# A change to a kernel

A Trainium2 kernel in raw Bass. Each change is traced through the code before it is run; then its result is given, and at the end why.

## The inputs

The reference program's inputs, by name, type and shape:

~~~text
x: float32 [2, 2048, 512]
ctx_1024: float32 [2, 128, 512]
mask_BxSxS2_ik1: int32 [2, 2048, 128]
L0_xattn_Wq: float32 [512, 1024]
L0_xattn_bq: float32 [1024]
L0_xattn_Wk: float32 [512, 1024]
L0_xattn_bk: float32 [1024]
L0_xattn_Wv: float32 [512, 1024]
L0_xattn_bv: float32 [1024]
L0_xattn_Wo: float32 [1024, 512]
L0_xattn_bo: float32 [512]
L0_xattn_gamma: float32 [512]
L0_xattn_beta: float32 [512]
L1_xattn_Wq: float32 [512, 512]
L1_xattn_Wk: float32 [512, 512]
L1_xattn_Wv: float32 [512, 512]
L1_xattn_Wo: float32 [512, 512]
L1_xattn_bo: float32 [512]
L1_xattn_ln_gamma: float32 [512]
L1_xattn_ln_beta: float32 [512]
~~~

## The kernel

This version passes the check below. Parts that the changes do not touch are left out, as marked.

~~~python
import math
from contextlib import ExitStack
import numpy as np
import concourse.bass as bass
from concourse import mybir
P = 128
B, S, D, KEYS = 2, 2048, 512, 128
H0, DK0 = 16, 64
H1, DK1 = 16, 32
E0, E1 = H0 * DK0, H1 * DK1
QB = 512
NB = B * S // QB
NBB = NB // B
QT = QB // P
KC = D // P
C0, C1 = E0 // P, E1 // P
HC0, HC1 = P // DK0, P // DK1
G = 4
HG = H0 // G
LN_EPS = 1e-5
SUM_EPS = 1e-15
SCALE1 = 1.0 / math.sqrt(DK1)
HEADROOM = 40.0
TW = C0 * P
def cross_attention_program(nc, x_t, x_n, mask_t, ctx_t, wq0, wk0, wv0, wo0, wq1, wk1, wv1, wo1,
# ... lines 26 to 28 left out
    ALU, ACT, AX = mybir.AluOpType, mybir.ActivationFunctionType, mybir.AxisListType
    u_dram = nc.dram_tensor("u_dram", [NB, QT, P, TW], f32, kind="Internal").ap()
    sums_dram = nc.dram_tensor("sums_dram", [NB, H0, QB], f32, kind="Internal").ap()
    r_dram = nc.dram_tensor("r_dram", [NB, QT, H0, P], f32, kind="Internal").ap()
    xb_dram = nc.dram_tensor("xb_dram", [NB, QT, P, D], f32, kind="Internal").ap()
    with ExitStack() as ctx:
        def sb(stack, name, shape, dt=f32):
            return stack.enter_context(nc.sbuf_tensor(name, shape, dt))
        def sem(name):
            return ctx.enter_context(nc.semaphore(name))
        regions, t = [], {}
        def region(kib, *layouts):
            for layout in layouts:
                with ExitStack() as stack:
                    layout(stack)
            sb(ctx, f"region{len(regions)}", [P, kib * 256])
            regions.append(kib)
        def put(stack, names, shape, dt=f32):
            for name in names.split():
                t[name] = sb(stack, name, shape, dt)
        def skip(stack, kib):
            sb(stack, f"skip{len(regions)}_{len(t)}_{kib}", [P, kib * 256])
        def named(names):
            return (t[name] for name in names.split())
# ... lines 53 to 86 left out
        region(8, lambda k: put(k, "x_raw", [P, KC, QB]), lambda k: put(k, "z0", [P, QT, D]))
        region(32, lambda k: (put(k, "wk1_sb wv1_sb", [P, KC, E1]), put(k, "xn", [P, QT, D]),
                              put(k, "mask_raw", [P, QB], i32), put(k, "mask_f", [P, QB]),
                              put(k, "sums_out", [P, QB]), put(k, "den", [P, NB // 2, P])),
               lambda k: put(k, "bv_sb", [P, E0]),
               lambda k: (put(k, "wq1_hi wq1_lo", [P, KC, E1], f32r), put(k, "wo1_hi wo1_lo", [P, C1, D], f32r)))
        region(4, lambda k: put(k, "ctx_sb", [P, KC, B * KEYS]), lambda k: put(k, "den1", [P, QB]))
        region(2, lambda k: put(k, "bo0_b", [P, D]), lambda k: put(k, "be1_b", [P, D]))
        k1_hi, k1_lo, v1, ctx_sb, summer, hs1, ident = named("k1_hi k1_lo v1 ctx_sb summer hs1 ident")
        g0_b, bb1_b, g1_b, be1_b, g0_col, b0_col, bq_sb, bk_sb, bq1_sb = named(
            "g0_b bb1_b g1_b be1_b g0_col b0_col bq_sb bk_sb bq1_sb")
        maxes, mx1, sh1, m_all, tile_mx, top, neg_mx, eps, m_eps, low_rows, top1 = named(
            "maxes mx1 sh1 m_all tile_mx top neg_mx eps m_eps low_rows top1")
        st0, st1, mv0, mv1, vs0, vs1, rs0, rs1, nu0, nu1, nm0, nm1, mhalf = named(
            "st0 st1 mv0 mv1 vs0 vs1 rs0 rs1 nu0 nu1 nm0 nm1 mhalf")
        wq0_hi, wq0_lo, wo0_hi, wo0_lo, scores, wk0_sb, wv0_sb = named(
            "wq0_hi wq0_lo wo0_hi wo0_lo scores wk0_sb wv0_sb")
        a1_hi, a1_lo, a1_raw, r1_hi, r1_split, s_stage = named("a1_hi a1_lo a1_raw r1_hi r1_split s_stage")
        q0_hi, q0_lo, yt_hi, yt_lo, q1_hi, q1_lo, r_first = named(
            "q0_hi q0_lo yt_hi yt_lo q1_hi q1_lo r_first")
        k0_hi, k0_lo, x_hi, x_lo, a_lo, a_hi, a_raw, wo_stage = named(
            "k0_hi k0_lo x_hi x_lo a_lo a_hi a_raw wo_stage")
        v0, u_out, w_stage, resid, z1, r_bc, x_raw, z0 = named("v0 u_out w_stage resid z1 r_bc x_raw z0")
        wk1_sb, wv1_sb, xn, mask_raw, mask_f, sums_out, den, bv_sb = named(
            "wk1_sb wv1_sb xn mask_raw mask_f sums_out den bv_sb")
        wq1_hi, wq1_lo, wo1_hi, wo1_lo, bo0_b, den1 = named("wq1_hi wq1_lo wo1_hi wo1_lo bo0_b den1")
        beta0_b, sel1_raw = w_stage[:, 0:D], w_stage[:, D:D + C1 * P]
        bank = [ctx.enter_context(nc.psum_tensor(f"bank{n}", [P, 512], f32)) for n in range(8)]
        A_BANKS, L0_BANKS = [bank[1], bank[0]], [bank[0], *bank[2:5]]
        U_BANKS, SUM_BANK = bank[5:7], bank[7]
        MAX_BANK, K1_BANKS = bank[2], [bank[1], bank[0], *bank[3:5]]
        Z_BANKS, TQ_BANKS, L_BANKS = bank[0:2], bank[2:4], bank[4:8]
        SUM1_BANK = TQ_BANKS[1]
        MAX1_BANKS = [Z_BANKS[0], Z_BANKS[1], Z_BANKS[1], L_BANKS[0]]
        def max1_bank(i, c):
            return Z_BANKS[0] if i == NB - 1 and c == C1 - 1 else MAX1_BANKS[c]
        LAST_BANKS = [[*TQ_BANKS, *Z_BANKS], [*TQ_BANKS, *L_BANKS[0:2]]]
        def sems(names):
            return (sem(name) for name in names.split())
        k0_loaded = [sem(f"k0_loaded{n}") for n in range(4)]
        v0_loaded, wq0_loaded, kv1_loaded, small_loaded, consts_loaded = sems(
            "v0_loaded wq0_loaded kv1_loaded small_loaded consts_loaded")
        x_loaded, mask_loaded, xn_loaded, xb_stored, u_stored, sums_stored = sems(
            "x_loaded mask_loaded xn_loaded xb_stored u_stored sums_stored")
        wo0_loaded, w1_loaded, den_loaded, r_stored = sems("wo0_loaded w1_loaded den_loaded r_stored")
        first_loaded = [sem(f"first_loaded{n}") for n in range(QT)]
        u_loaded = [sem(f"u_loaded{n}") for n in range(QT)]
        xb_loaded = [sem(f"xb_loaded{n}") for n in range(QT)]
        r_loaded = [sem(f"r_loaded{n}") for n in range(2)]
        sel_loaded, be1_loaded, out_stored = sems("sel_loaded be1_loaded out_stored")
        kv_psum_ready, k_hi_ready, kv_done, wq0_hi_ready, wq0_ready = sems(
            "kv_psum_ready k_hi_ready kv_done wq0_hi_ready wq0_ready")
        kv1_psum_ready, k1_hi_ready, kv1_done = sems("kv1_psum_ready k1_hi_ready kv1_done")
        x_hi_ready, x_ready, mask_ready, xb_ready = sems("x_hi_ready x_ready mask_ready xb_ready")
        q_psum_ready, q_hi_ready, q_ready, logits_ready, masked_ready = sems(
            "q_psum_ready q_hi_ready q_ready logits_ready masked_ready")
        tile_max_ready, max_row_ready, top_ready, all_max_ready, run_max_ready, shift_ready = sems(
            "tile_max_ready max_row_ready top_ready all_max_ready run_max_ready shift_ready")
        exp_ready, probs_ready, u_psum_ready, sums_psum_ready, u_saved = sems(
            "exp_ready probs_ready u_psum_ready sums_psum_ready u_saved")
        m_eps_ready, mhalf_ready, eps_ready, den_ready, rec_ready = sems(
            "m_eps_ready mhalf_ready eps_ready den_ready rec_ready")
        wo0_hi_ready, wo0_ready, w1_hi_ready, w1_ready, bb1_ready, hs_ready, bq1_psum_ready, bq1_ready = sems(
            "wo0_hi_ready wo0_ready w1_hi_ready w1_ready bb1_ready hs_ready bq1_psum_ready bq1_ready")
        attn0_ready, a0_hi_ready, a0_ready, o0_ready = sems("attn0_ready a0_hi_ready a0_ready o0_ready")
        z0_ready, bn0_ready, mv0_ready, var0_ready, nu0_ready, rstd0_ready, nm0_ready, n0_ready = sems(
            "z0_ready bn0_ready mv0_ready var0_ready nu0_ready rstd0_ready nm0_ready n0_ready")
        rg_ready, resid_ready = sems("rg_ready resid_ready")
        yt_psum_ready, yt_hi_ready, yt_ready, q1_psum_ready, q1_hi_ready, q1_ready = sems(
            "yt_psum_ready yt_hi_ready yt_ready q1_psum_ready q1_hi_ready q1_ready")
        logits1_ready, scores1_ready, max_row1_ready, top1_ready, amax1_ready, shift1_ready, probs1_ready = sems(
            "logits1_ready scores1_ready max_row1_ready top1_ready amax1_ready shift1_ready probs1_ready")
        sums1_psum_ready, den1_ready, rec1_ready, r1_hi_ready, r1_ready, bc1_ready, u1_psum_ready, u1_saved = sems(
            "sums1_psum_ready den1_ready rec1_ready r1_hi_ready r1_ready bc1_ready u1_psum_ready u1_saved")
        attn1_ready, a1_hi_ready, a1_ready, o1_ready = sems("attn1_ready a1_hi_ready a1_ready o1_ready")
        z1_ready, bn1_ready, mv1_ready, var1_ready, nu1_ready, rstd1_ready, nm1_ready, n1_ready = sems(
            "z1_ready bn1_ready mv1_ready var1_ready nu1_ready rstd1_ready nm1_ready n1_ready")
        ng1_ready, out_ready, last_ready = sems("ng1_ready out_ready last_ready")
        first_scaled = sem("first_scaled")
        block = ctx.enter_context(nc.Block())
        def heads(c):
            return range(HC1 * c, HC1 * (c + 1))
        def qcols(n):
            return slice(n * P, (n + 1) * P)
        def f(ap):
            return ap.bitcast(f32)
        @block.sync
        def _(sp):
            def chunks(w):
                return w.rearrange("(c p) n -> p c n", p=P)
            def load_x(i):
                if i > 0:
                    sp.wait_ge(x_ready, i)
                sp.dma_start(x_raw[:], x_t[i].rearrange("(c p) n -> p c n", p=P)).then_inc(x_loaded, 16)
            def load_mask(i):
                if i > 0:
                    sp.wait_ge(mask_ready, i)
                sp.dma_start(mask_raw[:], mask_t[i]).then_inc(mask_loaded, 16)
            def load_xn(i):
                if i > 0:
                    sp.wait_ge(xb_stored, 16 * i)
                sp.dma_start(xn[:], x_n[i].rearrange("(t p) n -> p t n", p=P)).then_inc(xn_loaded, 16)
            def store_xb(i):
                sp.wait_ge(xb_ready, i + 1)
                sp.dma_start(xb_dram[i].rearrange("t p n -> p t n"), xn[:]).then_inc(xb_stored, 16)
            def store_u(i):
                sp.wait_ge(u_saved, (C0 + 1) * i + C0)
                sp.dma_start(u_dram[i].rearrange("t p n -> p t n"),
                             u_out[:].rearrange("p t c q -> p t (c q)")).then_inc(u_stored, 16)
            def store_sums(i):
                sp.wait_ge(u_saved, (C0 + 1) * (i + 1))
                for g in range(G):
                    first = C0 * (g % 2) + g // 2
                    sp.dma_start(sums_dram[i, first:first + 2 * HG - 1:2, :],
                                 sums_out[32 * g:32 * g + HG, :]).then_inc(sums_stored, 16)
            def load_den(i):
                sp.wait_ge(sums_stored, 16 * G * (i + 1))
                for n in range(QT):
                    first = 64 * (i % 2) + H0 * n
                    sp.dma_start(den[first:first + H0, i // 2, :],
                                 sums_dram[i, :, qcols(n)]).then_inc(den_loaded, 16)
            def store_r(i):
                half = slice(64 * (i % 2), 64 * (i % 2) + 64)
                sp.dma_start(r_dram[i].rearrange("t r q -> (t r) q"), den[half, i // 2, :]).then_inc(r_stored, 16)
            sp.dma_start(ctx_sb[:], chunks(ctx_t)).then_inc(k0_loaded[0], 16)
            for n in range(4):
                cols = slice(n * E0 // 4, (n + 1) * E0 // 4)
                sp.dma_start(wk0_sb[:, :, cols], chunks(wk0)[:, :, cols]).then_inc(k0_loaded[n], 16)
            for dst, src in ((bk_sb, bk0), (bq_sb, bq0), (summer, sum_sel), (low_rows, low_row)):
                sp.dma_start(dst[:], src).then_inc(small_loaded, 16)
            sp.dma_start(bv_sb[:], bv0.partition_broadcast(P)).then_inc(small_loaded, 16)
            sp.dma_start(w_stage[:].rearrange("p (c n) -> p c n", c=KC), chunks(wq0)).then_inc(wq0_loaded, 16)
            sp.dma_start(wv0_sb[:], chunks(wv0)).then_inc(v0_loaded, 16)
            load_x(0)
            load_mask(0)
            load_xn(0)
            for dst, src in ((bo0_b, bo0), (g0_b, gamma0), (bb1_b, bo1), (g1_b, gamma1)):
                sp.dma_start(dst[:], src.partition_broadcast(P)).then_inc(consts_loaded, 16)
            for dst, src in ((ident, identity), (g0_col, gcol0), (b0_col, bcol0)):
                sp.dma_start(dst[:], src).then_inc(consts_loaded, 16)
            sp.wait_ge(wq0_ready, 1)
            sp.dma_start(sel1_raw, head_sel).then_inc(sel_loaded, 16)
            sp.dma_start(beta0_b, beta0.partition_broadcast(P)).then_inc(consts_loaded, 16)
            load_x(1)
            store_xb(0)
            load_xn(1)
            load_mask(1)
            load_x(2)
            sp.wait_ge(kv_done, C0 + B * E0 // 512)
            for dst, src in ((wk1_sb, wk1), (wv1_sb, wv1)):
                sp.dma_start(dst[:], chunks(src)).then_inc(kv1_loaded, 16)
            for i in range(1, NB):
                if i + 2 < NB:
                    load_x(i + 2)
                if i + 1 < NB:
                    load_mask(i + 1)
                if i == NB - 1:
                    sp.wait_ge(q_psum_ready, C0 * NB)
                    sp.dma_start(wo_stage[:].rearrange("p (c n) -> p c n", c=C0), chunks(wo0)).then_inc(wo0_loaded, 16)
                store_u(i - 1)
                store_sums(i - 1)
                store_xb(i)
                if i + 1 < NB:
                    load_xn(i + 1)
                load_den(i - 1)
            def load_u(i, n):
                if i > 0:
                    sp.wait_ge(o0_ready, QT * (i - 1) + n + 1)
                sp.dma_start(a_raw[:, n, :], u_dram[i, n]).then_inc(u_loaded[n], 16)
            def load_r(i, n):
                slot = n % 2
                sp.wait_ge(attn0_ready, QT * i + n - 1)
                for half in range(2):
                    sp.dma_start(r_bc[half * DK0:(half + 1) * DK0, slot, :],
                                 r_dram[i, n, half * C0:(half + 1) * C0, :].rearrange("r q -> (r q)")
                                 .partition_broadcast(DK0)).then_inc(r_loaded[slot], 16)
            def load_xb(i, n):
                if i > 0:
                    sp.wait_ge(yt_psum_ready, QT * (i - 1) + n + 1)
                    sp.wait_ge(rg_ready, 2 * (i - 1) + n // 2 + 1)
                sp.dma_start(z0[:, n, :], xb_dram[i, n]).then_inc(xb_loaded[n], 16)
            def store_out(i):
                sp.wait_ge(out_ready, 2 * (i + 1))
                sp.dma_start(out[i].rearrange("(t p) n -> p t n", p=P), z1[:]).then_inc(out_stored, 16)
            sp.wait_ge(logits_ready, H0 * NB)
            sp.wait_ge(u_stored, 16 * (NB - 1))
            for n in range(QT):
                load_u(0, n)
            sp.wait_ge(rec_ready, 1)
            store_r(0)
            sp.wait_ge(r_stored, 16)
            for n in range(QT):
                for half in range(2):
                    sp.dma_start(r_first[half * DK0:(half + 1) * DK0, n, :],
                                 r_dram[0, n, half * C0:(half + 1) * C0, :].rearrange("r q -> (r q)")
                                 .partition_broadcast(DK0)).then_inc(first_loaded[n], 16)
            sp.wait_ge(x_ready, NB)
            sp.wait_ge(xb_stored, 16 * NB)
            for n in range(QT):
                load_xb(0, n)
            sp.dma_start(be1_b[:], beta1.partition_broadcast(P)).then_inc(be1_loaded, 16)
            sp.wait_ge(u_psum_ready, C0 * NB)
            sp.wait_ge(sums_psum_ready, NB)
            sp.dma_start(s_stage[:, 0:2048].rearrange("p (c n) -> p c n", c=KC), chunks(wq1)).then_inc(w1_loaded, 16)
            sp.dma_start(s_stage[:, 2048:4096].rearrange("p (c n) -> p c n", c=C1), chunks(wo1)).then_inc(w1_loaded, 16)
            store_sums(NB - 1)
            store_u(NB - 1)
            load_den(NB - 1)
            for i in range(1, NB):
                sp.wait_ge(rec_ready, i + 1)
                store_r(i)
            sp.wait_ge(u_stored, 16 * NB)
            sp.wait_ge(r_stored, 16 * NB)
            for i in range(NB + 1):
                more = i + 1 < NB
                if more:
                    for n in (0, 1):
                        load_u(i + 1, n)
                        load_r(i + 1, n)
                if i >= 2:
                    store_out(i - 2)
                if more:
                    for n in (2, 3):
                        load_u(i + 1, n)
                        load_r(i + 1, n)
                    for n in range(QT):
                        load_xb(i + 1, n)
            for n in (1, 0, 2, 3):
                sp.wait_ge(*((out_ready, 2 * (NB - 1) + 1) if n == 0 else (last_ready, n)))
                sp.dma_start(out[NB - 1].rearrange("(t p) n -> p t n", p=P)[:, n, :],
                             z1[:, n, :]).then_inc(out_stored, 16)
            sp.wait_ge(out_stored, 16 * (NB - 1 + QT))
        @block.tensor
        def _(pe):
            def key_product(dst, w, c):
                for k in range(KC):
                    last = nc.tensor.matmul(dst[:, 0:B * KEYS], w[:, k, c * P:(c + 1) * P], ctx_sb[:, k, :],
                                            start=(k == 0), stop=(k == KC - 1))
                return last
            def value_product(dst, w, b, n):
                for k in range(KC):
                    last = nc.tensor.matmul(dst[:], ctx_sb[:, k, b * KEYS:(b + 1) * KEYS],
                                            w[:, k, n * 512:(n + 1) * 512], start=(k == 0), stop=(k == KC - 1))
                return last
            def split_product(dst, lhs, rhs, first, last):
                (lh, ll), (rh, rl) = lhs, rhs
                nc.tensor.matmul(dst, lh, rl, start=first, stop=False)
                nc.tensor.matmul(dst, ll, rh, start=False, stop=False)
                return nc.tensor.matmul(dst, lh, rh, start=False, stop=last)
            def max_row0(i):
                pe.wait_ge(tile_max_ready, i + 1)
                nc.tensor.transpose(MAX_BANK[0:1, 0:P], tile_mx[:], ident[:]).then_inc(max_row_ready, 1)
            def max_spread0(i):
                pe.wait_ge(top_ready, i + 1)
                nc.tensor.matmul(MAX_BANK[:, P:P + 1], top[0:1, :].to_broadcast([1, P]), ident[0:1, 0:1],
                                 start=True, stop=True).then_inc(all_max_ready, 1)
            def queries0(i):
                pe.wait_ge(x_ready, i + 1)
                for c in range(C0):
                    if C0 * i + c >= 2:
                        pe.wait_ge(q_ready, C0 * i + c - 1)
                    if c == 1 and i > 0:
                        pe.wait_ge(masked_ready, H0 * i - HC0)
                    for k in range(KC):
                        cols = slice(c * P, (c + 1) * P)
                        last = split_product(A_BANKS[c % 2][:], (wq0_hi[:, k, cols], wq0_lo[:, k, cols]),
                                             (x_hi[:, k, :], x_lo[:, k, :]), k == 0, k == KC - 1)
# ... lines 354 to 358 left out
            def logits0(i, c):
                ks = slice(i // NBB * KEYS, (i // NBB + 1) * KEYS)
                pe.wait_ge(q_ready, C0 * (i + 1))
                if not (i == 0 and c < 2):
                    pe.wait_ge(masked_ready, H0 * i + HC0 * (c - 1))
                for n, (kk, qq) in enumerate(((k0_hi, q0_lo), (k0_lo, q0_hi), (k0_hi, q0_hi))):
                    for a in range(HC0):
                        r = slice(a * DK0, (a + 1) * DK0)
                        last = nc.tensor.matmul(L0_BANKS[(HC0 * c + a) % 4][:], kk[r, c, ks], qq[r, c, :],
                                                start=(n == 0), stop=(n == 2))
                        if n == 2:
                            last.then_inc(logits_ready, 1)
            def row_sums(dst, j):
                for g in range(G):
                    last = nc.tensor.matmul(dst[32 * g:32 * g + 32, :], summer[:, j, :],
                                            scores[:, G * j + g, :], start=(j == 0), stop=(j == HG - 1))
                return last
# ... lines 376 to 454 left out
            def queries1(i, c):
                pe.wait_ge(yt_ready, QT * (i + 1))
                if c >= 2:
                    pe.wait_ge(q1_ready, C1 * i + c - 1)
                for k in range(KC):
                    cols = slice(c * P, (c + 1) * P)
                    last = split_product(TQ_BANKS[c % 2][:], (wq1_hi[:, k, cols], wq1_lo[:, k, cols]),
                                         (yt_hi[:, k, :], yt_lo[:, k, :]), k == 0, k == KC - 1)
                last.then_inc(q1_psum_ready, 1)
            def logits1(i, c):
                ks = slice(i // NBB * KEYS, (i // NBB + 1) * KEYS)
                pe.wait_ge(q1_ready, C1 * i + c + 1)
                if c == 0:
# ... lines 468 to 471 left out
                for n, (kk, qq) in enumerate(((k1_hi, q1_lo), (k1_lo, q1_hi), (k1_hi, q1_hi))):
                    for g in range(HC1):
                        if n == 0 and c >= 1:
                            pe.wait_ge(scores1_ready, H1 * i + HC1 * (c - 1) + g + 1)
                        r = slice(g * DK1, (g + 1) * DK1)
                        last = nc.tensor.matmul(L_BANKS[g][:], kk[r, c, ks], qq[r, c, :],
                                                start=(n == 0), stop=(n == 2))
                        if n == 2:
                            last.then_inc(logits1_ready, 1)
            def max_row1(i, c):
                if c == 0:
                    pe.wait_ge(*((z1_ready, QT * (i - 1) + 3) if i > 0 else (z0_ready, 3)))
                elif c == 1:
                    pe.wait_ge(*((z1_ready, QT * i) if i > 0 else (z0_ready, 4)))
                elif c == 2:
                    pe.wait_ge(shift1_ready, C1 * i + 2)
                pe.wait_ge(scores1_ready, H1 * i + HC1 * (c + 1))
                nc.tensor.transpose(max1_bank(i, c)[0:HC1, 0:P], mx1[:, HC1 * c:HC1 * (c + 1)],
                                    ident[:]).then_inc(max_row1_ready, 1)
            def max_spread1(i, c):
                pe.wait_ge(top1_ready, C1 * i + c + 1)
                nc.tensor.matmul(max1_bank(i, c)[:, P + HC1 * c:P + HC1 * (c + 1)],
                                 top1[0:HC1, c:c + 1].to_broadcast([HC1, P]), ident[0:HC1, 0:HC1],
                                 start=True, stop=True).then_inc(amax1_ready, 1)
            def sums1(i, c):
                pe.wait_ge(probs1_ready, H1 * i + HC1 * (c + 1))
                if c == 0:
                    pe.wait_ge(q1_ready, C1 * (i + 1))
                last = row_sums(SUM1_BANK, c)
                if c == C1 - 1:
                    last.then_inc(sums1_psum_ready, 1)
# ... lines 503 to 514 left out
            def spread1(i, c):
                pe.wait_ge(r1_ready, i + 1)
                if c >= 2:
                    pe.wait_ge(attn1_ready, C1 * i + c - 1)
                nc.tensor.matmul(TQ_BANKS[c % 2][:], hs1[:, c, :], r1_split[:],
                                 start=True, stop=True).then_inc(bc1_ready, 1)
            def spread_last(half, c):
                pe.wait_ge(r1_ready, NB + half)
                if half == 0 and c == 2:
                    pe.wait_ge(shift1_ready, C1 * NB)
                if half == 1:
                    pe.wait_ge(*((attn1_ready, C1 * (NB - 1) + c + 1) if c < 2 else (u1_saved, C1 * NB)))
                cols = slice(half * QB // 2, (half + 1) * QB // 2)
                nc.tensor.matmul(LAST_BANKS[half][c][:, cols], hs1[:, c, :], r1_split[:, cols],
                                 start=True, stop=True).then_inc(bc1_ready, 1)
            def output1(i, n):
# ... lines 531 to 538 left out
                for c in range(C1):
                    last = split_product(Z_BANKS[n % 2][:], (a1_hi[:, c, qcols(n)], a1_lo[:, c, qcols(n)]),
                                         (wo1_hi[:, c, :], wo1_lo[:, c, :]), c == 0, c == C1 - 1)
                last.then_inc(o1_ready, 1)
            for i in range(NB):
# ... lines 544 to 575 left out
                if i == 0:
                    for b in range(B):
                        pe.wait_ge(*((kv1_done, C1) if b == 0 else (u_saved, (C0 + 1) * NB)))
                        value_product(L_BANKS[b], wv1_sb, b, 0).then_inc(kv1_psum_ready, 1)
                    pe.wait_ge(w1_loaded, 32)
                    for c in range(C1):
                        for k in range(KC):
# ... lines 583 to 629 left out
        def _(act):
# ... lines 631 to 638 left out
            def x_high(i):
                act.wait_ge(x_loaded, 16 * (i + 1))
                if i > 0:
                    act.wait_ge(q_psum_ready, C0 * i)
                nc.scalar.activation(x_hi[:], x_raw[:], ACT.Copy).then_inc(x_hi_ready, 1)
            def mask_float(i):
                act.wait_ge(mask_loaded, 16 * (i + 1))
                if i > 0:
                    act.wait_ge(probs_ready, HG * i)
                nc.scalar.activation(mask_f[:], mask_raw[:], ACT.Copy).then_inc(mask_ready, 1)
            def q_high(i, c):
                act.wait_ge(q_psum_ready, C0 * i + c + 1)
                nc.scalar.activation(q0_hi[:, c, :], A_BANKS[c % 2][:], ACT.Identity,
                                     bias=bq_sb[:, c:c + 1]).then_inc(q_hi_ready, 1)
            def exponential(i, j):
                act.wait_ge(shift_ready, i + 1)
                four = scores[:, HG * j:HG * (j + 1), :]
                nc.scalar.activation(four, four, ACT.Exp, bias=neg_mx[:]).then_inc(exp_ready, 1)
            def wo0_high(half):
                act.wait_ge(wo0_loaded, 16)
                nc.scalar.activation(wo0_hi[:, 4 * half:4 * half + 4, :].rearrange("p c n -> p (c n)"),
                                     wo_stage[:, 2048 * half:2048 * (half + 1)], ACT.Copy).then_inc(wo0_hi_ready, 1)
            def save_u(i, first=0, last=C0):
                if i > 0:
                    act.wait_ge(u_stored, 16 * i)
                    act.wait_ge(sums_stored, 16 * G * i)
                else:
# ... lines 666 to 697 left out
            def k1_high(j):
                act.wait_ge(kv1_psum_ready, j + 1)
                nc.scalar.activation(k1_hi[:, j, :], K1_BANKS[j][:, 0:B * KEYS], ACT.Copy).then_inc(k1_hi_ready, 1)
            def a0_high(i, n):
                act.wait_ge(attn0_ready, QT * i + n + 1)
                nc.scalar.activation(a_hi[:, n, :], a_raw[:, n, :], ACT.Copy).then_inc(a0_hi_ready, 1)
            def normal0(i, n):
                act.wait_ge(nm0_ready, 2 * i + n // 2 + 1)
                nc.scalar.activation(z0[:, n, :], z0[:, n, :], ACT.Identity, bias=nm0[:, n:n + 1],
                                     scale=rs0[:, n:n + 1]).then_inc(n0_ready, 1)
            def yt_high(i, n):
                act.wait_ge(yt_psum_ready, QT * i + n + 1)
                nc.scalar.activation(yt_hi[:, :, qcols(n)], TQ_BANKS[n % 2][:].rearrange("p (c q) -> p c q", c=KC),
                                     ACT.Copy).then_inc(yt_hi_ready, 1)
            def q1_high(i, c):
                act.wait_ge(q1_psum_ready, C1 * i + c + 1)
                nc.scalar.activation(q1_hi[:, c, :], TQ_BANKS[c % 2][:], ACT.Identity,
                                     bias=bq1_sb[:, c:c + 1]).then_inc(q1_hi_ready, 1)
            def exponential1(i, h):
                act.wait_ge(shift1_ready, C1 * i + h // HC1 + 1)
                nc.scalar.activation(scores[:, h, :], scores[:, h, :], ACT.Exp, bias=sh1[:, h:h + 1],
                                     scale=SCALE1).then_inc(probs1_ready, 1)
            def save_u1(i, c):
                act.wait_ge(u1_psum_ready, C1 * i + max(c + 1, 3))
                nc.scalar.activation(a1_raw[:, c, :], L_BANKS[c][:], ACT.Copy).then_inc(u1_saved, 1)
            def a1_high(i, c):
                act.wait_ge(attn1_ready, C1 * i + c + 1)
                nc.scalar.activation(a1_hi[:, c, :], a1_raw[:, c, :], ACT.Copy).then_inc(a1_hi_ready, 1)
            def normal1(i, n):
                act.wait_ge(nm1_ready, i + 1)
                nc.scalar.activation(z1[:, n, :], z1[:, n, :], ACT.Identity, bias=nm1[:, n:n + 1],
                                     scale=rs1[:, n:n + 1]).then_inc(n1_ready, 1)
# ... lines 730 to 744 left out
            for i in range(NB):
# ... lines 746 to 750 left out
                else:
                    act.wait_ge(w1_loaded, 32)
                    for k in range(KC):
                        nc.scalar.activation(wq1_hi[:, k, :], s_stage[:, k * E1:(k + 1) * E1], ACT.Copy,
# ... lines 755 to 800 left out
            for half in range(2):
                cols = slice(half * QB // 2, (half + 1) * QB // 2)
                for c in range(C1):
                    act.wait_ge(attn1_ready, C1 * (i + half) + c + 1)
# ... lines 805 to 807 left out
        def _(dve):
# ... lines 809 to 817 left out
            for n in range(B * E0 // 512):
                dve.wait_ge(kv_psum_ready, C0 + n + 1)
                cols = slice((n % 2) * 512, (n % 2 + 1) * 512)
                nc.vector.tensor_tensor(v0[:, n // 2, cols], bank[n][:], bv_sb[:, cols], ALU.add).then_inc(kv_done, 1)
            def q_low(i, c):
                dve.wait_ge(q_hi_ready, C0 * i + c + 1)
                nc.vector.scalar_tensor_tensor(out=q0_lo[:, c, :], in0=A_BANKS[c % 2][:],
                                               scalar=bq_sb[:, c:c + 1], in1=f(q0_hi[:, c, :]),
                                               op0=ALU.add, op1=ALU.subtract).then_inc(q_ready, 1)
            def mask_scores(i):
                dve.wait_ge(mask_ready, i + 1)
                for h in range(H0):
                    dve.wait_ge(logits_ready, H0 * i + h + 1)
                    nc.vector.nop(nofuse=True)
                    nc.vector.tensor_tensor_reduce(out=scores[:, h, :], in0=L0_BANKS[h % 4][:], in1=mask_f[:],
                                                   scale=1.0, scalar=-3e38, op0=ALU.mult, op1=ALU.max,
                                                   accum_out=maxes[:, h:h + 1]).then_inc(masked_ready, 1)
            def running_max(i):
                dve.wait_ge(masked_ready, H0 * (i + 1))
                nc.vector.reduce_max(tile_mx[:], maxes[:], AX.X).then_inc(tile_max_ready, 1)
                dve.wait_ge(max_row_ready, i + 1)
                nc.vector.reduce_max(top[0:1, :], MAX_BANK[0:1, 0:P], AX.X).then_inc(top_ready, 1)
                if i + 1 < NB:
                    q_low(i + 1, 0)
                dve.wait_ge(all_max_ready, i + 1)
                now = m_all[:, i:i + 1]
                if i == 0:
                    nc.vector.tensor_copy(now, MAX_BANK[:, P:P + 1]).then_inc(run_max_ready, 1)
                else:
                    nc.vector.tensor_tensor(now, m_all[:, i - 1:i], MAX_BANK[:, P:P + 1],
                                            ALU.max).then_inc(run_max_ready, 1)
                dve.wait_ge(run_max_ready, i + 1)
                nc.vector.tensor_scalar(neg_mx[:], now, -1.0, None, ALU.mult).then_inc(shift_ready, 1)
            def mask_probs(i, j):
                dve.wait_ge(exp_ready, HG * i + j + 1)
                four = scores[:, HG * j:HG * (j + 1), :]
                nc.vector.tensor_tensor(four, four, mask_f[:].unsqueeze(1).to_broadcast([P, HG, QB]),
                                        ALU.mult).then_inc(probs_ready, 1)
            for c in range(C0):
                q_low(0, c)
            for i in range(NB - 1):
                mask_scores(i)
                running_max(i)
                for c in range(1, C0):
                    q_low(i + 1, c)
                    if 2 <= c < HG + 2:
                        mask_probs(i, c - 2)
            mask_scores(NB - 1)
            running_max(NB - 1)
            nc.vector.tensor_scalar(m_eps[:], m_all[:, NB - 1:NB], math.log(SUM_EPS), None,
                                    ALU.add).then_inc(m_eps_ready, 1)
            def divisors0(*blocks):
                for i in blocks:
                    dve.wait_ge(eps_ready, 1)
                    dve.wait_ge(den_loaded, 16 * QT * (i + 1))
                    half = slice(64 * (i % 2), 64 * (i % 2) + 64)
                    nc.vector.tensor_scalar(den[half, i // 2, :], den[half, i // 2, :], eps[half, i:i + 1], None,
                                            ALU.add).then_inc(den_ready, 1)
            def factors0(part, groups, blocks, done):
                dve.wait_ge(den_ready, done)
                nc.vector.reciprocal(den[part, groups, :], den[part, groups, :]).then_inc(rec_ready, blocks)
            def attention_first(n):
                dve.wait_ge(u_loaded[n], 16)
                dve.wait_ge(first_loaded[n], 32)
                nc.vector.tensor_tensor(a_raw[:, n, :], a_raw[:, n, :], r_first[:, n, :],
                                        ALU.mult).then_inc(attn0_ready, 1)
            def k1_low(j):
                dve.wait_ge(k1_hi_ready, j + 1)
                nc.vector.tensor_tensor(k1_lo[:, j, :], K1_BANKS[j][:, 0:B * KEYS], f(k1_hi[:, j, :]),
                                        ALU.subtract).then_inc(kv1_done, 1)
            divisors0(0)
            factors0(slice(0, 64), 0, 1, 1)
            mask_probs(NB - 1, 0)
            k1_low(0)
            mask_probs(NB - 1, 1)
            k1_low(1)
            mask_probs(NB - 1, 2)
            attention_first(0)
            mask_probs(NB - 1, 3)
            attention_first(1)
            k1_low(2)
            k1_low(3)
            attention_first(2)
            attention_first(3)
            divisors0(1)
            factors0(slice(64, P), 0, 1, 2)
            divisors0(2, 3, 4, 5)
            factors0(slice(0, P), slice(1, 3), 4, 6)
            divisors0(6)
            factors0(slice(0, 64), 3, 1, 7)
            def rows0(i, n):
                dve.wait_ge(o0_ready, QT * i + n + 1)
                dve.wait_ge(xb_loaded[n], 16 * (i + 1))
                nc.vector.tensor_tensor(z0[:, n, :], Z_BANKS[n % 2][:], z0[:, n, :], ALU.add).then_inc(z0_ready, 1)
            def statistics0(i, n):
                dve.wait_ge(z0_ready, QT * i + n + 1)
                nc.vector.bn_stats(st0[:, n, :], z0[:, n, :]).then_inc(bn0_ready, 1)
            def moments0(i, n):
                dve.wait_ge(bn0_ready, QT * i + n + 1)
                nc.vector.nop(nofuse=True)
                nc.vector.bn_aggr(mv0[:, n, :], st0[:, n, :]).then_inc(mv0_ready, 1)
            def yt_low(i, n):
                dve.wait_ge(yt_hi_ready, QT * i + n + 1)
                nc.vector.tensor_tensor(yt_lo[:, :, qcols(n)], TQ_BANKS[n % 2][:].rearrange("p (c q) -> p c q", c=KC),
                                        f(yt_hi[:, :, qcols(n)]), ALU.subtract).then_inc(yt_ready, 1)
            def q1_low(i, c):
                dve.wait_ge(q1_hi_ready, C1 * i + c + 1)
                nc.vector.scalar_tensor_tensor(out=q1_lo[:, c, :], in0=TQ_BANKS[c % 2][:], scalar=bq1_sb[:, c:c + 1],
                                               in1=f(q1_hi[:, c, :]), op0=ALU.add,
                                               op1=ALU.subtract).then_inc(q1_ready, 1)
            def scores_and_max1(i, h):
                dve.wait_ge(logits1_ready, H1 * i + h + 1)
                nc.vector.tensor_scalar(scores[:, h, :], L_BANKS[h % HC1][:], 1.0, -3e38,
                                        ALU.mult, ALU.max, accum_out=mx1[:, h:h + 1]).then_inc(scores1_ready, 1)
            def head_max(i, c):
                dve.wait_ge(max_row1_ready, C1 * i + c + 1)
                nc.vector.reduce_max(top1[0:HC1, c:c + 1], max1_bank(i, c)[0:HC1, 0:P], AX.X).then_inc(top1_ready, 1)
            def shift1(i, c):
                dve.wait_ge(amax1_ready, C1 * i + c + 1)
                hs = slice(HC1 * c, HC1 * (c + 1))
                nc.vector.tensor_scalar(sh1[:, hs], max1_bank(i, c)[:, P + HC1 * c:P + HC1 * (c + 1)],
                                        -SCALE1, HEADROOM, ALU.mult, ALU.add).then_inc(shift1_ready, 1)
            def divisors1(i):
                dve.wait_ge(sums1_psum_ready, i + 1)
                nc.vector.tensor_scalar(den1[:], SUM1_BANK[:], 1e-36, None, ALU.max).then_inc(den1_ready, 1)
                dve.wait_ge(den1_ready, i + 1)
                nc.vector.reciprocal(den1[:], den1[:]).then_inc(rec1_ready, 1)
                dve.wait_ge(rec1_ready, i + 1)
                dve.wait_ge(u1_psum_ready, C1 * (i + 1))
                nc.vector.tensor_copy(r1_hi[:], den1[:]).then_inc(r1_hi_ready, 1)
                dve.wait_ge(r1_hi_ready, i + 1)
                nc.vector.scalar_tensor_tensor(out=r1_split[:], in0=f(r1_hi[:]), scalar=low_rows[:], in1=den1[:],
                                               op0=ALU.mult, op1=ALU.add).then_inc(r1_ready, 1)
            def attention1(i, c):
                dve.wait_ge(bc1_ready, C1 * i + c + 1)
                dve.wait_ge(u1_saved, C1 * i + c + 1)
                nc.vector.tensor_tensor(a1_raw[:, c, :], a1_raw[:, c, :], TQ_BANKS[c % 2][:],
                                        ALU.mult).then_inc(attn1_ready, 1)
            def rows1(i, n):
                dve.wait_ge(o1_ready, QT * i + n + 1)
                dve.wait_ge(resid_ready, 2 * i + n // 2 + 1)
                if n == 0:
                    if i > 0:
                        dve.wait_ge(out_stored, 16 * i)
                    else:
                        dve.wait_ge(u_stored, 16 * NB)
                nc.vector.tensor_tensor(z1[:, n, :], Z_BANKS[n % 2][:], resid[:, n, :], ALU.add).then_inc(z1_ready, 1)
            def statistics1(i, n):
                dve.wait_ge(z1_ready, QT * i + n + 1)
                nc.vector.bn_stats(st1[:, n, :], z1[:, n, :]).then_inc(bn1_ready, 1)
            def moments1(i, n):
                dve.wait_ge(bn1_ready, QT * i + n + 1)
                nc.vector.nop(nofuse=True)
                nc.vector.bn_aggr(mv1[:, n, :], st1[:, n, :]).then_inc(mv1_ready, 1)
            for i in range(NB):
                before = i > 0
                if before:
                    shift1(i - 1, 1)
                    scores_and_max1(i - 1, H1 - 4)
                    scores_and_max1(i - 1, H1 - 3)
                    head_max(i - 1, 2)
                    scores_and_max1(i - 1, H1 - 2)
                    scores_and_max1(i - 1, H1 - 1)
                    shift1(i - 1, 2)
                rows0(i, 0)
                statistics0(i, 0)
                moments0(i, 0)
                if i == 0:
                    divisors0(NB - 1)
                    factors0(slice(64, P), NB // 2 - 1, 1, NB)
                if before:
                    head_max(i - 1, 3)
                    shift1(i - 1, 3)
                rows0(i, 1)
                statistics0(i, 1)
                moments0(i, 1)
                if before:
                    divisors1(i - 1)
                    attention1(i - 1, 0)
                    attention1(i - 1, 1)
                rows0(i, 2)
                if before:
                    attention1(i - 1, 2)
                    attention1(i - 1, 3)
                statistics0(i, 2)
                moments0(i, 2)
                if i == 0:
                    dve.wait_ge(r_stored, 16 * NB)
                    dve.wait_ge(sums_stored, 16 * G * NB)
                    dve.wait_ge(probs_ready, HG * NB)
                    dve.wait_ge(w1_hi_ready, KC + 1)
                    nc.vector.tensor_tensor(wo1_lo[:].rearrange("p c n -> p (c n)"), s_stage[:, 2048:4096],
                                            f(wo1_hi[:]).rearrange("p c n -> p (c n)"),
                                            ALU.subtract).then_inc(w1_ready, 1)
                rows0(i, 3)
                statistics0(i, 3)
                moments0(i, 3)
                yt_low(i, 0)
                yt_low(i, 1)
                if i == 0:
                    for b in range(B):
                        dve.wait_ge(kv1_psum_ready, C1 + b + 1)
                        nc.vector.tensor_copy(v1[:, b, :], L_BANKS[b][:]).then_inc(kv1_done, 1)
                    for k in range(KC):
                        last = nc.vector.scalar_tensor_tensor(out=wq1_lo[:, k, :], in0=s_stage[:, k * E1:(k + 1) * E1],
                                                              scalar=g0_col[:, k:k + 1], in1=f(wq1_hi[:, k, :]),
                                                              op0=ALU.mult, op1=ALU.subtract)
                    last.then_inc(w1_ready, 1)
                    dve.wait_ge(bq1_psum_ready, 1)
                    nc.vector.tensor_copy(bq1_sb[:], L_BANKS[2][:, 0:C1]).then_inc(bq1_ready, 1)
                if before:
                    for n in (0, 1):
                        rows1(i - 1, n)
                        statistics1(i - 1, n)
                yt_low(i, 2)
                yt_low(i, 3)
                if before:
                    rows1(i - 1, 2)
                    statistics1(i - 1, 2)
                q1_low(i, 0)
                if before:
# ... lines 1039 to 1072 left out
            for half in range(2):
                cols = slice(half * QB // 2, (half + 1) * QB // 2)
                nc.vector.reciprocal(den1[:, cols], den1[:, cols]).then_inc(rec1_ready, 1)
                dve.wait_ge(rec1_ready, NB + half)
# ... lines 1077 to 1098 left out
        def _(pool):
            def x_low(i):
                pool.wait_ge(x_hi_ready, i + 1)
                nc.gpsimd.tensor_tensor(x_lo[:], x_raw[:], f(x_hi[:]), ALU.subtract).then_inc(x_ready, 1)
            def x_and_bias(i):
                pool.wait_ge(xn_loaded, 16 * (i + 1))
                nc.gpsimd.tensor_tensor(xn[:], xn[:], bo0_b[:].unsqueeze(1).to_broadcast([P, QT, D]),
                                        ALU.add).then_inc(xb_ready, 1)
# ... lines 1107 to 1116 left out
            for half in range(2):
                pool.wait_ge(wo0_hi_ready, half + 1)
                cs = slice(4 * half, 4 * half + 4)
                nc.gpsimd.tensor_tensor(wo0_lo[:, cs, :].rearrange("p c n -> p (c n)"),
                                        wo_stage[:, 2048 * half:2048 * (half + 1)],
                                        f(wo0_hi[:, cs, :]).rearrange("p c n -> p (c n)"),
                                        ALU.subtract).then_inc(wo0_ready, 1)
            def attention0(i, n):
                pool.wait_ge(u_loaded[n], 16 * (i + 1))
                pool.wait_ge(r_loaded[n % 2], 32 * (2 * (i - 1) + n // 2 + 1))
                nc.gpsimd.tensor_tensor(a_raw[:, n, :], a_raw[:, n, :], r_bc[:, n % 2, :],
                                        ALU.mult).then_inc(attn0_ready, 1)
            def a0_low(i, n):
                pool.wait_ge(a0_hi_ready, QT * i + n + 1)
                nc.gpsimd.tensor_tensor(a_lo[:, n, :], a_raw[:, n, :], f(a_hi[:, n, :]),
                                        ALU.subtract).then_inc(a0_ready, 1)
            def a1_low(i, c):
                pool.wait_ge(a1_hi_ready, C1 * i + c + 1)
                nc.gpsimd.tensor_tensor(a1_lo[:, c, :], a1_raw[:, c, :], f(a1_hi[:, c, :]),
                                        ALU.subtract).then_inc(a1_ready, 1)
            def scales0(i, half):
                ts, step = slice(2 * half, 2 * half + 2), 2 * i + half + 1
                pool.wait_ge(mv0_ready, QT * i + 2 * half + 2)
                nc.gpsimd.nop(nofuse=True)
# ... lines 1141 to 1150 left out
            def scales1(i):
                pool.wait_ge(mv1_ready, QT * (i + 1))
                nc.gpsimd.nop(nofuse=True)
                nc.gpsimd.tensor_scalar(vs1[:], mv1[:, :, 1], LN_EPS, 1.0, ALU.add, ALU.mult).then_inc(var1_ready, 1)
                nc.gpsimd.tensor_scalar(nu1[:], mv1[:, :, 0], -1.0, 1.0, ALU.mult, ALU.mult).then_inc(nu1_ready, 1)
                pool.wait_ge(var1_ready, i + 1)
                nc.gpsimd.tensor_tensor(rs1[:], vs1[:], mhalf[:], ALU.pow).then_inc(rstd1_ready, 1)
                pool.wait_ge(rstd1_ready, i + 1)
                pool.wait_ge(nu1_ready, i + 1)
                nc.gpsimd.tensor_tensor(nm1[:], nu1[:], rs1[:], ALU.mult).then_inc(nm1_ready, 1)
            def scale_last(n):
                one, step = slice(n, n + 1), NB + n
                pool.wait_ge(mv1_ready, QT * (NB - 1) + n + 1)
                nc.gpsimd.nop(nofuse=True)
# ... lines 1165 to 1175 left out
            def tiles(half):
                return slice(2 * half, 2 * half + 2)
            def wide(row):
                return row[:].unsqueeze(1).to_broadcast([P, 2, D])
            def resid_scale(i, half):
                pool.wait_ge(n0_ready, QT * i + 2 * half + 2)
                if i > 0:
                    pool.wait_ge(z1_ready, QT * (i - 1) + 2 * half + 2)
                nc.gpsimd.tensor_tensor(resid[:, tiles(half), :], z0[:, tiles(half), :], wide(g0_b),
                                        ALU.mult).then_inc(rg_ready, 1)
            def resid_bias(i, half):
                pool.wait_ge(rg_ready, 2 * i + half + 1)
                nc.gpsimd.tensor_tensor(resid[:, tiles(half), :], resid[:, tiles(half), :], wide(bb1_b),
                                        ALU.add).then_inc(resid_ready, 1)
            def out_scale(i, half):
                pool.wait_ge(n1_ready, QT * i + 2 * half + 2)
                nc.gpsimd.tensor_tensor(z1[:, tiles(half), :], z1[:, tiles(half), :], wide(g1_b),
                                        ALU.mult).then_inc(ng1_ready, 1)
            def out_bias(i, half):
                if i == 0 and half == 0:
                    pool.wait_ge(be1_loaded, 16)
                pool.wait_ge(ng1_ready, 2 * i + half + 1)
                nc.gpsimd.tensor_tensor(z1[:, tiles(half), :], z1[:, tiles(half), :], wide(be1_b),
                                        ALU.add).then_inc(out_ready, 1)
# ... lines 1200 to 1232 left out
            for half in range(2):
                cols = slice(half * QB // 2, (half + 1) * QB // 2)
                for c in range(C1):
                    pool.wait_ge(a1_hi_ready, C1 * (i + half) + c + 1)
# ... lines 1237 to 1246 left out
def kernel(x, ctx_1024, mask_BxSxS2_ik1, L0_xattn_Wq, L0_xattn_bq, L0_xattn_Wk, L0_xattn_bk, L0_xattn_Wv,
# ... lines 1248 to 1262 left out
    def columns(v, chunks):
        return np.asarray(v).reshape(chunks, P).T
# ... lines 1265 to 1278 left out
    args = [nc.dram_tensor(k, a.shape, mybir.dt.from_np(a.dtype), kind="ExternalInput").ap()
            for k, a in arrays.items()]
    out = nc.dram_tensor("out", (NB, QB, D), mybir.dt.float32, kind="ExternalOutput").ap()
# ... lines 1282 to 1285 left out
~~~

## The check

Each version is built for the chip and then run in the instruction-level simulator with its race detector on. The run must end, and the outputs must be finite and agree with the reference within bounds. A version can fail by a data race, a semaphore race, a deadlock, NaN or inf, wrong values, a read of memory that it has not written, or a refusal by the build. The simulator fills memory that was never written with NaN and refuses most reads of bytes that still belong to an earlier tile. The race detector takes semaphore waits and drains, with what follows from them, as order. Queue order serves between TensorE's matmuls and transposes, except in the row-tile case below; on another engine it does not order a compute instruction's write after an earlier compute instruction's read, whatever the distance. It also counts as data races, when nothing orders them, two engines on one PSUM bank and 32-partition quadrant, reads included; two matmuls from different row tiles of one tiling mode into one bank and quadrant; and two Pool instructions in which different Q7 cores both read or both write the same 16 partitions, the cores being counted from each operand's start partition. A wait on an engine's compute instruction covers its earlier compute instructions. Most reads of SBUF or PSUM bytes last written under another tensor's name are refused, padding included.

## Change 1, to the kernel above

~~~diff
--- before.py
+++ after.py
@@ -243,12 +243,13 @@
                 if i == NB - 1:
                     sp.wait_ge(q_psum_ready, C0 * NB)
                     sp.dma_start(wo_stage[:].rearrange("p (c n) -> p c n", c=C0), chunks(wo0)).then_inc(wo0_loaded, 16)
+                if i > 1:
+                    load_den(i - 2)
                 store_u(i - 1)
                 store_sums(i - 1)
                 store_xb(i)
                 if i + 1 < NB:
                     load_xn(i + 1)
-                load_den(i - 1)
             def load_u(i, n):
                 if i > 0:
                     sp.wait_ge(o0_ready, QT * (i - 1) + n + 1)
@@ -270,10 +271,11 @@
                 sp.dma_start(out[i].rearrange("(t p) n -> p t n", p=P), z1[:]).then_inc(out_stored, 16)
             sp.wait_ge(logits_ready, H0 * NB)
             sp.wait_ge(u_stored, 16 * (NB - 1))
-            for n in range(QT):
-                load_u(0, n)
+            load_u(0, 0)
             sp.wait_ge(rec_ready, 1)
             store_r(0)
+            for n in range(1, QT):
+                load_u(0, n)
             sp.wait_ge(r_stored, 16)
             for n in range(QT):
                 for half in range(2):
@@ -291,6 +293,7 @@
             sp.dma_start(s_stage[:, 2048:4096].rearrange("p (c n) -> p c n", c=C1), chunks(wo1)).then_inc(w1_loaded, 16)
             store_sums(NB - 1)
             store_u(NB - 1)
+            load_den(NB - 2)
             load_den(NB - 1)
             for i in range(1, NB):
                 sp.wait_ge(rec_ready, i + 1)
@@ -892,8 +895,8 @@
             mask_probs(NB - 1, 1)
             k1_low(1)
             mask_probs(NB - 1, 2)
+            mask_probs(NB - 1, 3)
             attention_first(0)
-            mask_probs(NB - 1, 3)
             attention_first(1)
             k1_low(2)
             k1_low(3)
~~~

### Trace

1. The diff, in its order:
   - SP loop, ahead of `store_u(i - 1)`: adds `load_den(i - 2)` for `i > 1`. It touches `sums_dram`, `den`, `sums_stored` and `den_loaded`.
   - SP loop, end of each trip: drops `load_den(i - 1)`.
   - SP after the loop: only `load_u(0, 0)` stays before `rec_ready`, and `load_u(0, 1..3)` follow `store_r(0)`. They touch `a_raw` and `u_loaded[n]`.
   - SP tail: adds `load_den(NB - 2)` before `load_den(NB - 1)`.
   - DVE: `mask_probs(NB - 1, 3)` moves ahead of `attention_first(0)`. It touches `scores`, `probs_ready` and `attn0_ready`.

2. Coverage of `den`. NB is 8. Trips i=2..7 load blocks 0..5, and the tail loads 6 and 7. Each block is loaded once in the same relative order, 64 counts each, 512 in all. Block 6 writes partitions 0..63 of column 3; block 7 writes 64..127. `factors0(slice(0, 64), 3, 1, 7)` touches only the first half, so it cannot meet block 7's load.

3. Is the source of each load complete? Trip 2: `load_den(0)` waits `sums_stored` 64, with only `store_sums(0)` issued. Trip 5: `load_den(3)` waits 256, with stores 0..3 issued. Trip 7: it waits 384, with 0..5 issued. All are exact totals. In the tail, `load_den(6)` waits 448 after `store_sums(7)` has been issued. Could stores of block 7 meet that wait? `store_sums(7)` first waits `u_saved` 72, and ACT's `save_u(7)` waited `act.wait_ge(sums_stored, 16 * G * i)`, 448, before its copies. So 448 was already reached when block 7's stores began.

4. The dropped wait also separated successive `store_sums` calls. `store_sums(i)` still waits `u_saved` 9(i+1), behind `save_u(i)`'s wait for `sums_stored` 64i, so `sums_out` is not refilled under a store and the counts do not mix.

5. `den_loaded`: DVE waits 64(i+1) while later blocks may be in flight on one semaphore. The Trainium skill's DMA page warns that such a count can be filled by a later DMA. Before the change, `load_den(1)` could be issued with nothing waiting for `load_den(0)`'s completion, and block 7 could be in flight behind block 6. The new order puts 6 and 7 closer but adds no new pair or threshold to that stream. Some risk stays, of a kind the version that passes already carries.

6. `load_u` move. The loads still follow `logits_ready` 128 and `u_stored` 112, so `a_raw[:, 1..3]` and `u_dram[0]` have at least their former ordering. Does `rec_ready` 1 need `u_loaded`? DVE runs `divisors0(0)` and `factors0(..., 1, 1)` before any `attention_first`. They need `eps_ready` and `den_loaded` 64, issued in trip 2. No cycle. `first_loaded[n]` comes after `r_stored` 16 as before.

7. `mask_probs(7, 3)` waits `exp_ready` 32 through `HG * i + j + 1`. `exponential(7, 3)` waits `shift_ready` 8, given by `running_max(7)` earlier on DVE. A cycle would need ACT to place `a0_high(0, 0)`, which waits `attn0_ready` 1, before that exponential. That ACT order is left out. In data, `scores` heads 12..15 are disjoint from `a_raw` and `r_first`; DVE's own totals remain 32 and 4.

8. Can the late `load_den(6)` deadlock? DVE's `divisors0(6)` waits 448 before `rows0(0, 0)`. SP reaches `load_den(6)` only after `u_psum_ready` 64, `sums_psum_ready` 8 and `u_saved` 72. The probabilities for block 7 are finished by `mask_probs(7, 3)`, and all `k1_low` and `attention_first` calls precede `divisors0(6)`. Already `divisors0(7)`, right after `moments0(0, 0)`, needed `u_saved` 72, so those saves can depend on at most `z0_ready` 1 and `mv0_ready` 1. `normal0(0, 0)` needs `mv0_ready` 2 through `scales0`, so it cannot stand ahead of them. The remaining hole is PE placing an `output0(0, 2)` that needs `z0_ready` 1 before the last `values0(7)`; that order is left out.

9. Aliasing. `den` occupies the last 2 KiB of the 32 KiB region, under `wo1_lo`. The writer of `wo1_lo` waits `r_stored` 128, which follows every load, reciprocal and `store_r`. Later loads do not escape this.

10. Weighing: no printed line gives a failure. The riskiest new access is the tail `load_den(6)`, whose source is closed by `sp.wait_ge(sums_stored, 16 * G * (i + 1))` together with `save_u(7)`'s wait. What remains is deadlock through unseen PE or ACT order, ranked first, then the shared `den_loaded` count. The forecast is a pass.

Verdict before the run: it passes the check (chance of passing: 82 in 100).

### Result

The version failed with a semaphore race.

~~~text
SemaphoreRace: DVE (I-7220) waits for semaphore $117 den_loaded >= 448, which can be met by SP (I-255) (incremented it to 400), SP (I-256) (incremented it to 416), SP (I-257) (incremented it to 432), SP (I-258) (incremented it to 448) and also by SP (I-260) (incremented it to 464), SP (I-261) (incremented it to 480), SP (I-262) (incremented it to 496), SP (I-263) (incremented it to 512): on hardware the wait may pass after either.
~~~

## Trying a fix

DVE's wait for `den_loaded` 448 is `divisors0(6)`. I-255 to I-258, reaching 400 to 448, are the four DMAs of `load_den(6)`; I-260 to I-263, reaching 464 to 512, are those of `load_den(7)`. The added tail line issues `load_den(NB - 2)` after `store_sums(7)`, so the `sums_stored` 512 wait of `load_den(7)` names only DMAs issued before block 6's loads. Formerly `store_r(0)`, awaited through `r_stored` 16, stood between the two loads, as a later awaited store still does for the earlier pairs. Step 5 overlooked that awaited store. Block 7's increments must follow either DVE's wait or block 6's increments. Having each `load_den(i)` first wait for 64i supplies the second order for this pair and, directly, for every earlier pair, keeping the new schedule.

~~~diff
--- before.py
+++ after.py
@@ -201,4 +201,6 @@
                                  sums_out[32 * g:32 * g + HG, :]).then_inc(sums_stored, 16)
             def load_den(i):
+                if i > 0:
+                    sp.wait_ge(den_loaded, 16 * QT * i)
                 sp.wait_ge(sums_stored, 16 * G * (i + 1))
                 for n in range(QT):
~~~

Before `load_den(i)` is issued, exactly 64i counts have been issued on `den_loaded`, so each new SP wait is exact and depends only on DMAs already started. It cannot close a deadlock cycle. At the tail, 448 is reached before any increment of block 7 can start. DVE's thresholds and all totals stay unchanged. The remaining risk is a second fault from the moved loads or the DVE reordering, hidden by the first one; none appears in the printed lines. Chance of passing: 90 in 100.

The patched version passed the check.

The pass confirms that waiting for the earlier blocks' full count before each load removes the race, and no second fault showed; the patched version was not run on a chip. It cures the fault. It gives up overlap between the last two `load_den` calls; under the check the earlier pairs were already ordered by awaited stores. The run does not test the waits singly: under the check the one ahead of `load_den(NB - 1)` in the tail should suffice. The others replace order inferred from later stores with direct order.

## Why change 1 failed

The deciding rule is that an increment which a wait did not count is safe when it is ordered after the wait, or after the increments that the wait counted. Under the check, the wait on `store_r(0)`, which SP issued after `load_den(6)`, gave the second order: on each engine that a later DMA of the same queue uses, its increment lands after the earlier writes.

The Trainium skill's DMA page denies completion order per issuing engine. By its rule for k, the 4-partition stores of `store_sums(7)` use at most 4 engines, so they prove little. `store_r(0)`, on 16 engines by that rule and awaited through `r_stored` 16, likely gave the chip-side order before the change. The same page reports stale partitions on trn2 from two DMAs in flight on one semaphore.

The trace in hindsight. Step 5 reached the right semaphore and dismissed it: "The new order puts 6 and 7 closer but adds no new pair or threshold to that stream." It assumed that the old order also left neighbouring loads unordered, and said "`load_den(1)` could be issued with nothing waiting for `load_den(0)`'s completion". That is false under the check: `load_den(1)` came after `load_xn(3)`'s wait for `xb_stored` 48, raised by `store_xb(2)`, which SP issued after `load_den(0)`. The claim that block 7 could already be in flight behind block 6 fails too, since SP issued `store_r(0)` after `load_den(6)` and waited for it before `load_den(7)`, so the unordered pair was new.

Repeating that test per pair would have shown the failure. In the new loop `store_xb(i)`, awaited by `load_xn(i + 1)`, still separates `load_den(i - 2)` from `load_den(i - 1)`. In the tail no DMA is both issued after block 6's load and awaited before block 7's. Step 10's "no printed line gives a failure" is false too, since the printed SP order and DVE's wait for 448 give it; the step ranked an unseen deadlock above this count and forecast a pass.

To carry over. When a DMA on a cumulatively counted semaphore is moved, check for each neighbouring pair that the second is ordered after the consumer's wait for the first, or that something awaited between them proves the first complete. A wait on DMAs issued before the first does not prove that, and later DMAs of the same queue awaited in its place must together use every engine that the first one uses. A wait for the first one's own full count is the direct proof.
